# A change to a kernel

A Trainium2 kernel in raw Bass. Each change is traced through the code before it is run; then its result is given, and at the end why.

## The inputs

From the reference program:

~~~python
kernel_name = 'mk_vit_tower_d1_tok_img512_r4_8607b3'
~~~

The reference program's inputs, by name, type and shape:

~~~text
x: float32 [128, 3, 64, 64]
L0_tok_w: float32 [128, 768]
L0_tok_b: float32 [128]
L0_attn_qkv_w: float32 [384, 128]
L0_attn_proj_w: float32 [128, 128]
L0_attn_proj_b: float32 [128]
L0_ffn_router_w: float32 [128, 8]
L0_ffn_router_b: float32 [8]
L0_ffn_Wi: float32 [8, 128, 512]
L0_ffn_Wh: float32 [8, 128, 512]
L0_ffn_b: float32 [8, 512]
L0_ffn_Wo: float32 [8, 128, 128]
L0_ffn_bo: float32 [8, 128]
~~~

## The kernel

This version passes the check below. Parts that the changes do not touch are left out, as marked.

~~~python
from contextlib import ExitStack
import concourse.bass as bass
from concourse import mybir
ALU = mybir.AluOpType
ACT = mybir.ActivationFunctionType
AX_X = mybir.AxisListType.X
F32 = mybir.dt.float32
F16 = mybir.dt.float16
I32 = mybir.dt.int32
P = 128
IMAGES = 128
PATCHES = 16
TOKENS = IMAGES * PATCHES
KCH = 6
HEADS, DH = 8, 16
EXPERTS, TOPK = 8, 2
GATES = 4 * P
ROW_TILES = 4
SUPER = ROW_TILES * P
NSUPER = TOKENS // SUPER
TILES = NSUPER * ROW_TILES
STREAMS = 2
ROUNDS = NSUPER // STREAMS
LN_EPS = 1e-5
RSQRT_GUESS = float(0x5F3759DF)
NEWTON = 3
BIG = 3.0e38
TINY = 2.0 ** -100
W_TOP = 1024.0
EXPONENT = 0x7F800000
TWICE_BIAS = float(254 << 23)
IN_HI, IN_LO, HID_HI, HID_LO = range(4)
SEQ = EXPERTS * TOPK * PATCHES
HALF = SEQ // 2
UNROLL = P // PATCHES
BODIES = IMAGES // UNROLL
C_IDENT = 0
C_BAND = 128
C_OWN = 160
C_RANK = 166
C_COLS = 174
def vit_moe_lstm_kernel(nc, patches, tok_w, tok_b, qkv_w, proj_w, proj_b, router_w, router_b,
                        w_in, w_hid, gate_b, w_out, out_b, consts, out):
    with ExitStack() as ctx:
        def sb(name, shape, dt=F32):
            return ctx.enter_context(nc.sbuf_tensor(name, shape, dt))
        def sem(name):
            return ctx.enter_context(nc.semaphore(name))
        quads = [ctx.enter_context(nc.psum_tensor(f"quad{z}", [P, 4, 512], F32)) for z in range(2)]
        gate_bank = [[quads[0][:, 2 * g + par, :] for par in range(2)] for g in range(2)]
        turned = [quads[1][:, g, 0:P] for g in range(2)]
        yT_bank, y_bank = (quads[1][:, 2 + n, 0:P] for n in range(2))
        cst = sb("cst", [P, C_COLS])
# ... lines 54 to 77 left out
        B = []
# ... lines 79 to 97 left out
        xm = sb("xm", [P, 2, 2, SEQ], F16)
        h16 = sb("h16", [P, 2, 2, SEQ], F16)
        hs = sb("hs", [P, 2, SEQ])
        gt = work[:, 0:12 * P].rearrange("p (g n) -> p g n", g=2)
# ... lines 102 to 108 left out
        scr_c = nc.dram_tensor("scr_c", [IMAGES, 16, PATCHES], F32).ap()
        scr_m = nc.dram_tensor("scr_m", [IMAGES, 16, PATCHES], F16).ap()
        names = """const_in w_small_in w_out_in stage_in stage_free diff_ready top_ready top_done prep_done w_ready
            xT_ready zeroed xm_ready ones_ready passed dve_done tok_w_in routed gap_ready gexp_ready ck_ready yT_psum yT_ready y_psum y_ready y_out""".split()
        S = {n: sem(n) for n in names}
        names = """patches_in patches_first embedded hT_ready h1_tr h1_ready xn_ready xn_tr xnT_ready qkv_ready q_copied v_copied
            kx_ready scores_ready split_ready shifted exp_ready p_ready ax_ready axT_ready heads_ready oT_ready proj_ready h2_ready
            xn2_ready xn2_tr xn2T_ready xT_hi xT_lo router_ready ck_tr ckT_ready
            gates_ready ifg_ready o_ready c_ready thc_ready state_ready tr_ready h_ready hid_ready low_ready hc_done mixed m_in c_in prod_ready
            scr_stored""".split()
        pair = {n: [sem(f"{n}{z}") for z in range(2)] for n in names}
# ... lines 120 to 123 left out
        def _(sp):
            def load_patches(z, i):
                tokens = bass.ds((i * STREAMS + z) * SUPER, SUPER)
                for chunks, arrived in ((slice(0, KCH // 2), "patches_first"), (slice(KCH // 2, KCH), "patches_in")):
                    sp.dma_start(B[z]["pt"][:, chunks, :], patches_v[:, chunks, tokens]
                                 ).then_inc(pair[arrived][z], 16)
# ... lines 130 to 139 left out
            def load_expert(e):
                for dst, src in ((stage[1:P, 0, :], w_in[bass.ds(e, 1), 1:P, :]),
                                 (stage[0:1, 0, :], gate_b[bass.ds(e, 1), :].unsqueeze(1)),
                                 (stage[:, 1, :], w_hid[bass.ds(e, 1), :, :])):
                    sp.dma_start(dst, src.rearrange("e p n -> (e p) n")).then_inc(S["stage_in"], 16)
                sp.dma_start(stage[1:P, 2, :], w_in[bass.ds(e, 1), 0, :].rearrange("e n -> (e n)")
                             .partition_broadcast(P - 1)).then_inc(S["stage_in"], 16)
# ... lines 147 to 156 left out
            def load_masks(n, half):
                src = scr_m[bass.ds(2 * n, 2), :, :].rearrange("s k b -> (s k b)")
                sp.dma_start(mst[1:P, half, :], src.partition_broadcast(P - 1)).then_inc(pair["m_in"][half], 16)
            def load_weights(n, half):
                src = scr_c[bass.ds(2 * n, 2), :, :].rearrange("s k b -> (s k b)")
                sp.dma_start(cst_s[:, half, :], src.partition_broadcast(P)).then_inc(pair["c_in"][half], 16)
            def store_tile(t, n):
                sp.wait_ge(S["y_ready"], n)
                sp.sem_inc(S["passed"])
                sp.dma_start(out_v[:, bass.ds(t, 1), :], h2[:, bass.ds(t, 1), :]).then_inc(S["y_out"], 16)
            def store_routing(n):
                z, window = n % STREAMS, slice(n * SUPER, (n + 1) * SUPER)
                sp.wait_ge(pair["ckT_ready"][z], n // STREAMS + 1)
                for scr, src in ((scr_m, maskT[16:32, window]), (scr_c, ckT[0:16, window])):
                    sp.dma_start(scr[bass.ds(n * 32, 32), :, :].rearrange("s k b -> k s b"),
                                 src.rearrange("k (s b) -> k s b", b=PATCHES)).then_inc(pair["scr_stored"][z], 16)
# ... lines 173 to 181 left out
            for z in range(STREAMS):
                sp.wait_ge(pair["scr_stored"][z], 32 * ROUNDS)
            def steps(j, first, last):
                for u in range(0, UNROLL, 4):
                    if last and u == UNROLL - 4:
                        break
                    s, n = j * UNROLL + u, j * (UNROLL // 2) + (u // 2 + 2)
                    sp.wait_ge(S["xm_ready"], s + 2)
                    load_masks(n, 0)
                    sp.wait_ge(S["xm_ready"], s + 4)
                    load_masks(n + 1, 1)
                    sp.wait_ge(pair["hc_done"][1], s + 2 + 2)
                    sp.sem_inc(S["passed"])
                    load_weights(n, 0)
                    sp.wait_ge(pair["hc_done"][1], s + 4 + 2)
                    sp.sem_inc(S["passed"])
                    load_weights(n + 1, 1)
                if not first:
                    store_tile(j - 1, j + 1)
            steps(0, True, False)
# ... lines 202 to 207 left out
        def _(pe):
            def tiles(z, bank):
                return [quads[z][:, bank, t * P:(t + 1) * P] for t in range(ROW_TILES)]
            def turn_rows(z, bank, rows, ready):
                for t in range(ROW_TILES):
                    m = pe.transpose(tiles(z, bank)[t], rows[t], ident)
                m.then_inc(pair[ready][z], 1)
            def embed(z, i):
                for c in range(KCH):
                    if c % (KCH // 2) == 0:
                        pe.wait_ge(pair["patches_in" if c else "patches_first"][z], (i + 1) * 16)
                    m = pe.matmul(quads[z][:, 0, :], tokw[:, c, :], B[z]["pt"][:, c, :],
                                  start=c == 0, stop=c == KCH - 1)
                m.then_inc(pair["embedded"][z], 1)
            def warm_up(z, times):
                for _ in range(times):
                    pe.matmul(quads[z][:, 2, :], tokw[:, 0, :], tokw[:, 1:5, :], start=True, stop=True)
# ... lines 225 to 229 left out
            def attention(i, last):
# ... lines 231 to 245 left out
                for z in range(STREAMS):
# ... lines 247 to 258 left out
                    m.then_inc(pair["scores_ready"][z], 1)
                if not last:
                    pe.wait_ge(pair["split_ready"][0], i + 1)
                    embed(0, i + 1)
# ... lines 263 to 268 left out
                for z in range(STREAMS):
                    vt, axT = B[z]["vt"], B[z]["axT"].rearrange("p (r q) -> p r q", q=32)
                    if not last:
                        pe.wait_ge(pair["hT_ready"][z], i + 2)
                    pe.wait_ge(pair["axT_ready"][z], i + 1)
# ... lines 274 to 276 left out
                            for c in range(4):
                                b0 = c * 8 + t * 2
                                m = pe.matmul(quads[z][32 * c:32 * c + 32, j, t * 64:(t + 1) * 64],
                                              vt[32 * j:32 * j + 32, t, 32 * c:32 * c + 32],
                                              axT[32 * j:32 * j + 32, b0:b0 + 2, :], start=True, stop=True)
                    m.then_inc(pair["heads_ready"][z], 1)
                for z in range(STREAMS):
                    pe.wait_ge(pair["oT_ready"][z], i + 1)
                    for t in range(ROW_TILES):
                        m = pe.matmul(tiles(z, 0)[t], B[z]["oT"][:, t * P:(t + 1) * P], projw[:, :],
                                      start=True, stop=True)
                    m.then_inc(pair["proj_ready"][z], 1)
                for z in range(STREAMS):
                    pe.wait_ge(pair["xn2_ready"][z], i + 1)
                    turn_rows(z, 1, [B[z]["xn"][:, t, :] for t in range(ROW_TILES)], "xn2_tr")
                for z in range(STREAMS):
                    pe.wait_ge(pair["xn2T_ready"][z], i + 1)
                    for t in range(ROW_TILES):
                        m = pe.matmul(quads[z][:, 2, t * EXPERTS:(t + 1) * EXPERTS],
                                      B[z]["xnT"][:, t * P:(t + 1) * P], rw_sb[:, :], start=True, stop=True)
                    m.then_inc(pair["router_ready"][z], 1)
            with pe.Fori(0, ROUNDS - 1) as i:
                attention(i, False)
            attention(ROUNDS - 1, True)
            pe.wait_ge(S["ck_ready"], 1)
            for n in range(NSUPER):
                z, bank = n % STREAMS, 2 + n // STREAMS
                for t in range(ROW_TILES):
                    m = pe.transpose(tiles(z, bank)[t][0:4 * EXPERTS, :], ck[:, n * ROW_TILES + t, :], ident)
                m.then_inc(pair["ck_tr"][z], 1)
            def gates(g, par):
                return gate_bank[g][par]
            def from_inputs(g, s, par, passes=range(3)):
                pe.wait_ge(S["xm_ready"], s + 1)
                for n in passes:
                    part, w = ((0, IN_HI), (0, IN_LO), (1, IN_HI))[n]
                    for q in range(4):
                        e = 4 * g + q
                        pe.matmul(gates(g, par)[32 * q:32 * q + 32], xm[:, par, part, 32 * e:32 * e + 32],
                                  w16[:, e, w, :], start=n == 0, stop=False)
            def from_hidden(g, s, par, passes=range(3)):
                for n in passes:
                    part, w = ((0, HID_HI), (0, HID_LO), (1, HID_HI))[n]
                    if n == 0:
                        pe.wait_ge(pair["h_ready"][g], s + 1)
                    if n == 2:
                        pe.wait_ge(pair["low_ready"][g], s + 1)
                    for q in range(4):
                        e = 4 * g + q
                        m = pe.matmul(gates(g, par)[32 * q:32 * q + 32], h16[:, 1 - par, part, 32 * e:32 * e + 32],
                                      w16[:, e, w, :], start=False, stop=n == 2)
                if n == 2:
                    m.then_inc(pair["gates_ready"][g], 1)
            def turn(g, s):
                pe.wait_ge(pair["state_ready"][g], s + 1)
                pe.transpose(turned[g], state[:, g, :], ident).then_inc(pair["tr_ready"][g], 1)
            pe.wait_ge(S["w_ready"], 1)
            pe.wait_ge(S["zeroed"], 1)
            for z in range(STREAMS):
                pe.wait_ge(pair["ckT_ready"][z], ROUNDS)
            from_inputs(0, 0, 0)
            from_inputs(1, 0, 0)
            from_hidden(0, 0, 0)
            def output(t, operands):
                tokens = bass.ds(t * P, P)
                for n in operands:
                    if n == 0:
                        pe.wait_ge(S["yT_ready"], t + 1)
                        for g in range(2):
                            pe.wait_ge(pair["mixed"][g], t * UNROLL + (UNROLL + 1))
                        pe.matmul(yT_bank, bo2[:, :], ckT[0:2 * EXPERTS, tokens], start=True, stop=False)
                    else:
                        m = pe.matmul(yT_bank, wo[:, n - 1, :], mix[:, n - 1, tokens], start=False, stop=n == EXPERTS)
                if EXPERTS in operands:
                    m.then_inc(S["yT_psum"], 1)
            def turn_output(t):
                pe.wait_ge(S["yT_ready"], t + 2)
                pe.wait_ge(S["y_ready"], t + 1)
                pe.transpose(y_bank, yT, ident).then_inc(S["y_psum"], 1)
            OUTPUT_AT = [(), (0, 1), (2,), (3,), (4,), (5,), (6, 7, 8), ()]
            def steps(j, first, last):
                for u in range(UNROLL):
                    s, par = j * UNROLL + u, u % 2
                    end = last and u == UNROLL - 1
                    if not end:
                        from_inputs(0, s + 1, 1 - par, (0,))
                    if u or not first:
                        turn(1, s - 1)
                    if not first:
                        output(j - 1, OUTPUT_AT[u])
                        if u == UNROLL - 1:
                            turn_output(j - 1)
                    if not end:
                        from_inputs(0, s + 1, 1 - par, (1, 2))
                    from_hidden(1, s, par)
                    if not end:
                        from_inputs(1, s + 1, 1 - par, (0,))
                    turn(0, s)
                    if not end:
                        from_inputs(1, s + 1, 1 - par, (1, 2))
                        from_hidden(0, s + 1, 1 - par)
                if last:
                    turn(1, IMAGES - 1)
            steps(0, True, False)
            with pe.Fori(1, BODIES - 1) as j:
                steps(j, False, False)
            steps(BODIES - 1, False, True)
            output(BODIES - 1, range(EXPERTS + 1))
            turn_output(BODIES - 1)
        @block.scalar
        def _(act):
            def copy(z, i, after, dst, bank, ready):
                act.wait_ge(pair[after][z], i + 1)
                act.activation(dst, quads[z][:, bank, :], ACT.Copy).then_inc(pair[ready][z], 1)
            def own_head(z, dst, src, n, scale=C_OWN):
                return act.activation(dst, src, ACT.Identity, scale=cst[:, scale + n:scale + n + 1])
            act.wait_ge(S["w_small_in"], 16 * 6)
            act.wait_ge(S["const_in"], 16)
            def embedding(z, i):
                act.wait_ge(pair["embedded"][z], i + 1)
                act.activation(B[z]["hT"], quads[z][:, 0, :], ACT.Identity, bias=tokb[:, 0:1]
                               ).then_inc(pair["hT_ready"][z], 1)
            for z in range(STREAMS):
                embedding(z, 0)
            def attention(i, last):
                for z in range(STREAMS):
                    copy(z, i, "h1_tr", B[z]["h1_f"], 1, "h1_ready")
                for z in range(STREAMS):
                    copy(z, i, "xn_tr", B[z]["xnT"], 2, "xnT_ready")
                for z in range(STREAMS):
                    act.wait_ge(pair["qkv_ready"][z], i + 1)
                    own_head(z, B[z]["kx"][:, 0, :], quads[z][:, 1, :], 0)
                    own_head(z, B[z]["kx"][:, 1, :], quads[z][:, 1, :], 1).then_inc(pair["kx_ready"][z], 1)
                for z in range(STREAMS):
                    act.wait_ge(pair["scores_ready"][z], i + 1)
                    s_all = quads[z][:, :, 0:256].rearrange("p c (r i k) -> p c r i k", i=2, k=PATCHES)
                    for n, dst in enumerate(("s_b", "s_e")):
                        ins = own_head(z, B[z][dst].rearrange("p (c r k) -> p c r k", c=4, k=PATCHES),
                                       s_all[:, :, :, n, :], n + 2)
                    ins.then_inc(pair["split_ready"][z], 1)
                for w in range(2):
                    for z in range(STREAMS):
                        act.wait_ge(pair["shifted"][z], i * 2 + (w + 1))
                        act.activation(B[z]["s_e"], B[z]["s_b"], ACT.Exp).then_inc(pair["exp_ready"][z], 1)
                    if w == 0 and not last:
                        embedding(0, i + 1)
                for z in range(STREAMS):
                    act.wait_ge(pair["p_ready"][z], i + 1)
                    for n in range(2):
                        ins = own_head(z, B[z]["ax"].rearrange("p (r k) -> p r k", k=32)
                                       [:, :, n * PATCHES:(n + 1) * PATCHES],
                                       B[z]["s_p"].rearrange("p (r k) -> p r k", k=PATCHES), n + 2)
                    ins.then_inc(pair["ax_ready"][z], 1)
                if not last:
                    embedding(1, i + 1)
                for z in range(STREAMS):
                    act.wait_ge(pair["h2_ready"][z], i + 1)
                    act.activation(h2[:, bass.ds((i * STREAMS + z) * ROW_TILES, ROW_TILES), :], B[z]["h1"], ACT.Copy)
                for z in range(STREAMS):
                    copy(z, i, "xn2_tr", B[z]["xnT"], 1, "xn2T_ready")
                    act.wait_ge(pair["xn2T_ready"][z], i + 1)
                    act.activation(xT[:, 0, bass.ds((i * STREAMS + z) * SUPER, SUPER)], B[z]["xnT"], ACT.Copy
                                   ).then_inc(pair["xT_hi"][z], 1)
            with act.Fori(0, ROUNDS - 1) as i:
                attention(i, False)
            attention(ROUNDS - 1, True)
            act.wait_ge(S["gap_ready"], 1)
            act.activation(rt[:, 7, :], rt[:, 6, :], ACT.Exp).then_inc(S["gexp_ready"], 1)
            for n in range(NSUPER):
                z, bank, window = n % STREAMS, 2 + n // STREAMS, slice(n * SUPER, (n + 1) * SUPER)
                act.wait_ge(pair["ck_tr"][z], n // STREAMS + 1)
                act.activation(maskT[0:32, window], quads[z][0:32, bank, :], ACT.Copy)
                act.activation(ckT[:, window], quads[z][0:32, bank, :], ACT.Copy).then_inc(pair["ckT_ready"][z], 1)
            def gate_tanh(g, s, par, gates, ready):
                if ready == "ifg_ready":
                    act.wait_ge(pair["gates_ready"][g], s + 1)
                act.activation(gt[:, g, gates], gate_bank[g][par][:, gates], ACT.Tanh, scale=unscale[:, g:g + 1]
                               ).then_inc(pair[ready][g], 1)
            def cell_tanh(g, s):
                act.wait_ge(pair["c_ready"][g], s + 1)
                act.activation(thc[:, g, :], gt[:, g, 4 * P:5 * P], ACT.Tanh, scale=0.5
                               ).then_inc(pair["thc_ready"][g], 1)
            def state_high(g, s, par):
                act.wait_ge(pair["tr_ready"][g], s + 1)
                act.activation(h16[:, par, 0, g * HALF:(g + 1) * HALF], turned[g], ACT.Copy
                               ).then_inc(pair["h_ready"][g], 1)
            def state_whole(g, s, par):
                act.wait_ge(pair["hc_done"][g], s + 1)
                act.activation(hs[:, par, g * HALF:(g + 1) * HALF], turned[g], ACT.Copy
                               ).then_inc(pair["hid_ready"][g], 1)
            IFG, O = slice(0, 3 * P), slice(3 * P, 4 * P)
            act.wait_ge(S["w_ready"], 1)
            gate_tanh(0, 0, 0, IFG, "ifg_ready")
            def copy_output(t):
                act.wait_ge(S["yT_psum"], t + 1)
                act.activation(yT, yT_bank, ACT.Copy).then_inc(S["yT_ready"], 1)
            def steps(j, first, last):
                for u in range(UNROLL):
                    s, par = j * UNROLL + u, u % 2
                    if u or not first:
                        state_high(1, s - 1, 1 - par)
                    if u or not first:
                        state_whole(1, s - 1, 1 - par)
                    gate_tanh(0, s, par, O, "o_ready")
                    if u == UNROLL - 1 and not first:
                        copy_output(j - 1)
                    cell_tanh(0, s)
                    gate_tanh(1, s, par, IFG, "ifg_ready")
                    state_high(0, s, par)
                    state_whole(0, s, par)
                    gate_tanh(1, s, par, O, "o_ready")
                    cell_tanh(1, s)
                    if not (last and u == UNROLL - 1):
                        gate_tanh(0, s + 1, 1 - par, IFG, "ifg_ready")
                if last:
                    state_high(1, IMAGES - 1, 1)
                    state_whole(1, IMAGES - 1, 1)
            steps(0, True, False)
            with act.Fori(1, BODIES - 1) as j:
                steps(j, False, False)
            steps(BODIES - 1, False, True)
            copy_output(BODIES - 1)
        @block.vector
        def _(dve):
            LINKS = 86
            dve.wait_ge(S["const_in"], 16)
            dve.wait_ge(S["w_small_in"], 16 * 6)
            def weights_top(e):
                dve.wait_ge(S["diff_ready"], e + 1)
                power, minus_inverse, top = (scl[:, n:n + 1] for n in (0, 1, 8))
                chain = (lambda: dve.tensor_reduce(top, stage[:, 0:2, :].rearrange("p a n -> p (a n)"), AX_X, ALU.max,
                                                   apply_absolute_value=True),
                         lambda: dve.tensor_scalar(top, top, TINY, None, ALU.max),
                         lambda: dve.tensor_scalar(power.bitcast(I32), top.bitcast(I32), EXPONENT, None,
                                                   ALU.bitwise_and),
                         lambda: dve.tensor_scalar(top.bitcast(I32), power.bitcast(I32), -1.0, TWICE_BIAS,
                                                   ALU.mult, ALU.add),
                         lambda: dve.tensor_scalar(minus_inverse, top, -1.0, None, ALU.mult))
                for m, op in enumerate(chain):
                    if m < len(chain) - 1:
                        op().then_inc(S["top_done"], 1)
                        dve.wait_ge(S["top_done"], e * (len(chain) - 1) + (m + 1))
                    else:
                        op().then_inc(S["top_ready"], 1)
            TOPS = 4
            def attention(i, last):
                count, before = [0], [None, None]
                def one(z, op, after=None, times=(1, 1), ready=None):
                    if before[z] is not None:
                        done, per_round, n = before[z]
                        dve.wait_ge(done, i * per_round + n)
                    if after is not None:
                        dve.wait_ge(pair[after][z], i * times[0] + times[1])
                    ins = op(z)
                    if ready is not None:
                        before[z] = (pair[ready][z], times[0], times[1])
                        ins.then_inc(pair[ready][z], 1)
                    else:
                        count[0] += 1
                        before[z] = (S["dve_done"], LINKS, count[0])
                        ins.then_inc(S["dve_done"], 1)
                def both(op, after=None, times=(1, 1), ready=None):
                    for z in range(STREAMS):
                        one(z, op, after, times, ready)
                def joint(op, waits=True):
                    if waits:
                        done, per_round, n = before[1]
                        dve.wait_ge(done, i * per_round + n)
                    count[0] += 1
                    before[0] = before[1] = (S["dve_done"], LINKS, count[0])
                    op().then_inc(S["dve_done"], 1)
                def tt(out, a, b, op):
                    return dve.tensor_tensor(out, a, b, op)
                def ts(out, a, s1, s2, op0, op1=None):
                    if op1 is None:
                        return dve.tensor_scalar(out, a, s1, None, op0)
                    return dve.tensor_scalar(out, a, s1, s2, op0, op1)
                def stt(out, a, s1, b, op0, op1):
                    return dve.scalar_tensor_tensor(out=out, in0=a, scalar=s1, in1=b, op0=op0, op1=op1)
                def small(z, n, width=ROW_TILES):
                    return st[:, z, n, 0:width]
                def layernorm(src, after, ready, src_op=None):
                    for z in range(STREAMS):
                        if src_op is not None:
                            one(z, src_op, after, ready="h2_ready")
                            dve.wait_ge(pair["h2_ready"][z], i + 1)
                        elif after is not None:
                            dve.wait_ge(pair[after][z], i + 1)
                        for t in range(ROW_TILES):
                            count[0] += 1
                            dve.bn_stats(bn[:, z, t, :], B[z][src][:, t, :]).then_inc(S["dve_done"], 1)
                        before[z] = (S["dve_done"], LINKS, count[0])
                    even, odd, m2 = bn[:, :, :, 1], bn[:, :, :, 4], (bn[:, :, :, 2], bn[:, :, :, 5])
                    total, delta, var, y, t = (st[:, :, n, 0:ROW_TILES] for n in (0, 1, 3, 4, 5))
                    joint(lambda: tt(delta, even, odd, ALU.subtract))
                    joint(lambda: tt(var, *m2, ALU.add), False)
                    joint(lambda: tt(total, even, odd, ALU.add), False)
                    joint(lambda: stt(delta, delta, 0.25 * P, delta, ALU.mult, ALU.mult))
                    joint(lambda: ts(total, total, 0.5, None, ALU.mult), False)
                    joint(lambda: tt(var, delta, var, ALU.add))
                    joint(lambda: ts(var, var, 1.0 / P, LN_EPS, ALU.mult, ALU.add))
                    joint(lambda: ts(sti[:, :, :], var.bitcast(I32), 1, None, ALU.logical_shift_right))
# ... lines 579 to 590 left out
                def keys(a):
                    return a.rearrange("p (r k) -> p r k", k=PATCHES)
                def per_row(z, n):
                    return small(z, n, 32).unsqueeze(2).to_broadcast([P, 32, PATCHES])
                def own_col(n):
                    return cst[:, C_OWN + n:C_OWN + n + 1]
# ... lines 597 to 603 left out
                def shift(z, w):
                    band = cst[:, C_BAND + w * PATCHES:C_BAND + (w + 1) * PATCHES] \
                        .unsqueeze(1).to_broadcast([P, 32, PATCHES])
                    one(z, lambda z: tt(keys(B[z]["s_b"]), keys(B[z]["s_a"]), band, ALU.add))
                    one(z, lambda z: dve.tensor_reduce(small(z, 0, 32), keys(B[z]["s_b"]), AX_X, ALU.max))
                    one(z, lambda z: tt(keys(B[z]["s_b"]), keys(B[z]["s_b"]), per_row(z, 0), ALU.subtract),
                        None, (2, w + 1), "shifted")
# ... lines 611 to 613 left out
                for w in range(2):
# ... lines 615 to 618 left out
                    both(lambda z: tt(keys(B[z][dst]), keys(B[z]["s_e"]), per_row(z, 2), ALU.mult))
                    if w == 0 and not last:
                        weights_top(i * TOPS + 2)
                    if w == 0:
# ... lines 623 to 627 left out
                def parts(z, j):
                    return (quads[z][:, j, 0:256].rearrange("p (t h q) -> p t h q", t=4, h=2),
                            B[z]["oT"].rearrange("p (t j q) -> p t j q", t=4, j=4)[:, :, j, :])
# ... lines 631 to 639 left out
                        ins = stt(own, heads[:, :, 1, :], own_col(5), own, ALU.mult, ALU.add)
                    ins.then_inc(pair["oT_ready"][z], 1)
                    before[z] = (pair["oT_ready"][z], 1, 1)
                layernorm("h1", "proj_ready", "xn2_ready",
                          lambda z: tt(B[z]["h1_f"], B[z]["h1_f"], quads[z][:, 0, :], ALU.add))
                weights_top(i * TOPS + (3 if last else 4))
                for_all = lambda z: bass.ds((i * STREAMS + z) * SUPER, SUPER)
                both(lambda z: tt(xT[:, 1, for_all(z)], B[z]["xnT"], xT[:, 0, for_all(z)], ALU.subtract), "xT_hi",
                     ready="xT_lo")
                both(lambda z: tt(lg[:, LOGITS, bass.ds((i * STREAMS + z) * ROW_TILES, ROW_TILES)],
                                  quads[z][:, 2, 0:32].rearrange("p (t e) -> p t e", e=EXPERTS),
                                  rb_sb[:, :].unsqueeze(1).to_broadcast([P, ROW_TILES, EXPERTS]), ALU.add),
                     "router_ready")
                assert last or count[0] == LINKS, count[0]
            LOGITS, SCORE, FIRST, SECOND, REST, EQUAL = range(6)
            weights_top(0)
            with dve.Fori(0, ROUNDS - 1) as i:
                attention(i, False)
            attention(ROUNDS - 1, True)
            chained = [0]
            def chain(ins):
                chained[0] += 1
                ins.then_inc(S["routed"], 1)
                dve.wait_ge(S["routed"], chained[0])
            def cols(n):
                return rt[:, n, :].unsqueeze(2).to_broadcast([P, TILES, EXPERTS])
            rank = cst[:, C_RANK:C_RANK + EXPERTS].unsqueeze(1).to_broadcast([P, TILES, EXPERTS])
            dve.wait_ge(S["dve_done"], ROUNDS * LINKS)
            for n, (src, hot) in enumerate(((LOGITS, FIRST), (REST, SECOND))):
                chain(dve.tensor_reduce(rt[:, n, :], lg[:, src], AX_X, ALU.max))
                chain(dve.tensor_tensor(lg[:, EQUAL], lg[:, src], cols(n), ALU.is_equal))
                chain(dve.tensor_tensor(lg[:, SCORE], lg[:, EQUAL], rank, ALU.mult))
                chain(dve.tensor_reduce(rt[:, 2, :], lg[:, SCORE], AX_X, ALU.max))
                chain(dve.tensor_tensor(lg[:, hot], lg[:, SCORE], cols(2), ALU.is_equal))
                if n == 0:
                    chain(dve.scalar_tensor_tensor(out=lg[:, REST], in0=lg[:, FIRST], scalar=-BIG,
                                                   in1=lg[:, LOGITS], op0=ALU.mult, op1=ALU.add))
            dve.tensor_tensor(rt[:, 6, :], rt[:, 1, :], rt[:, 0, :], ALU.subtract).then_inc(S["gap_ready"], 1)
            def choice(k, rows):
                return ck[:, :, rows:rows + 16].rearrange("p t (e k) -> p t e k", k=2)[:, :, :, k]
            for k, hot in enumerate((FIRST, SECOND)):
                chain(dve.tensor_copy(choice(k, 16), lg[:, hot]))
            dve.wait_ge(S["gexp_ready"], 1)
            chain(dve.tensor_scalar(rt[:, 3, :], rt[:, 7, :], 1.0, None, ALU.add))
            chain(dve.reciprocal(rt[:, 4, :], rt[:, 3, :]))
            chain(dve.tensor_tensor(rt[:, 5, :], rt[:, 7, :], rt[:, 4, :], ALU.mult))
            for k, hot in enumerate((FIRST, SECOND)):
                chain(dve.scalar_tensor_tensor(out=choice(k, 0), in0=lg[:, hot], scalar=0.5, in1=cols(4 + k),
                                               op0=ALU.mult, op1=ALU.mult))
            dve.sem_inc(S["ck_ready"])
            for z in range(STREAMS):
                dve.wait_ge(pair["xT_lo"][z], ROUNDS)
            dve.memset(xT[0:1, 0, :], 1.0).then_inc(S["xT_ready"], 1)
            dve.memset(xT[0:1, 1, :], 0.0).then_inc(S["xT_ready"], 1)
            dve.memset(gt[:, :, 4 * P:], 0.0).then_inc(S["zeroed"], 1)
            dve.memset(h16[:, :, 0, 0:HALF], 0.0).then_inc(pair["h_ready"][0], 1)
            dve.memset(h16[:, :, 0, HALF:], 0.0).then_inc(pair["h_ready"][1], 1)
            for g in range(2):
                dve.memset(h16[:, :, 1, g * HALF:(g + 1) * HALF], 0.0).then_inc(pair["low_ready"][g], 1)
            dve.memset(prod[:, 0, 0:P], 0.0).then_inc(S["y_ready"], 1)
            dve.memset(yT, 0.0).then_inc(S["yT_ready"], 1)
            dve.wait_ge(S["zeroed"], 1)
            dve.wait_ge(S["y_ready"], 1)
            dve.wait_ge(S["yT_ready"], 1)
            for g in range(2):
                dve.wait_ge(pair["h_ready"][g], 1)
                dve.wait_ge(pair["low_ready"][g], 1)
            def products(g, s):
                dve.wait_ge(pair["ifg_ready"][g], s + 1)
                dve.scalar_tensor_tensor(out=prod[:, g, :].rearrange("p (a u) -> p a u", u=P),
                                         in0=gt[:, g, 0:2 * P].rearrange("p (a u) -> p a u", u=P), scalar=1.0,
                                         in1=gt[:, g, 2 * P:].rearrange("p (a u) -> p a u", a=2)[:, :, 0:P],
                                         op0=ALU.add, op1=ALU.mult).then_inc(pair["prod_ready"][g], 1)
            def cell(g, s):
                dve.wait_ge(pair["prod_ready"][g], s + 1)
                dve.scalar_tensor_tensor(out=gt[:, g, 4 * P:5 * P], in0=prod[:, g, P:], scalar=0.5,
                                         in1=prod[:, g, 0:P], op0=ALU.mult, op1=ALU.add
                                         ).then_inc(pair["c_ready"][g], 1)
            def cols(g):
                return slice(g * HALF, (g + 1) * HALF)
            def new_state(g, s):
                dve.wait_ge(pair["o_ready"][g], s + 1)
                dve.wait_ge(pair["thc_ready"][g], s + 1)
                dve.scalar_tensor_tensor(out=state[:, g, :], in0=gt[:, g, 3 * P:4 * P], scalar=1.0,
                                         in1=thc[:, g, :], op0=ALU.add, op1=ALU.mult
                                         ).then_inc(pair["state_ready"][g], 1)
            def state_low(g, s, par):
                dve.wait_ge(pair["h_ready"][g], s + 2)
                dve.wait_ge(pair["hid_ready"][g], s + 1)
                dve.tensor_tensor(h16[:, par, 1, cols(g)], hs[:, par, cols(g)], h16[:, par, 0, cols(g)],
                                  ALU.subtract).then_inc(pair["low_ready"][g], 1)
            def masked_input(s, par, half, in_half, count):
                dve.wait_ge(pair["m_in"][half], count)
                x_s = xT[:, :, bass.ds(s * PATCHES, PATCHES)].unsqueeze(2).to_broadcast([P, 2, 16, PATCHES])
                m_s = mst[:, half, in_half * SEQ:(in_half + 1) * SEQ].unsqueeze(1).to_broadcast([P, 2, SEQ])
                dve.tensor_tensor(xm[:, par, :, :].rearrange("p a (k b) -> p a k b", b=PATCHES), x_s,
                                   m_s.rearrange("p a (k b) -> p a k b", b=PATCHES), ALU.mult
                                   ).then_inc(S["xm_ready"], 1)
            dve.wait_ge(S["xT_ready"], 2)
            dve.wait_ge(S["ones_ready"], 5)
            masked_input(0, 0, 0, 0, 16)
            masked_input(1, 1, 0, 1, 16)
            def add_output(t):
                dve.wait_ge(S["y_psum"], t + 1)
                row = h2[:, bass.ds(t, 1), :]
                dve.tensor_tensor(row, y_bank.unsqueeze(1), row, ALU.add).then_inc(S["y_ready"], 1)
            def steps(j, first, last):
                for u in range(UNROLL):
                    s, par = j * UNROLL + u, u % 2
                    products(0, s)
                    if u or not first:
                        state_low(1, s - 1, 1 - par)
                    cell(0, s)
                    if u < UNROLL - 2 or not last:
                        n = u // 2 + 1
                        masked_input(s + 2, par, n % 2, par, j * (16 * UNROLL // 4) + (n // 2 + 1) * 16)
                    new_state(0, s)
                    products(1, s)
                    state_low(0, s, par)
                    cell(1, s)
                    new_state(1, s)
                if last:
                    state_low(1, IMAGES - 1, 1)
                if not first:
                    add_output(j - 1)
            steps(0, True, False)
            with dve.Fori(1, BODIES - 1) as j:
                steps(j, False, False)
            steps(BODIES - 1, False, True)
            add_output(BODIES - 1)
        @block.gpsimd
        def _(pool):
            for g in range(2):
                pool.memset(hs[:, g, :], 0.0).then_inc(pair["hc_done"][g], 2)
                pool.memset(hc[:, g * HALF:(g + 1) * HALF], 0.0).then_inc(pair["mixed"][g], 1)
            pool.memset(mst[0:1, :, :], 1.0).then_inc(S["ones_ready"], 1)
            pool.memset(scl[:, 7:8], 1.0 / W_TOP).then_inc(S["ones_ready"], 1)
            pool.memset(scl[:, 6:7], -W_TOP).then_inc(S["ones_ready"], 1)
            pool.memset(stage[0:1, 2, :], 0.0).then_inc(S["ones_ready"], 1)
            pool.memset(scl[:, 9:10], 0.0).then_inc(S["ones_ready"], 1)
            pool.wait_ge(S["ones_ready"], 5)
            STEPS = 9
            with pool.Fori(0, EXPERTS) as e:
                count = [0]
                def step(ins):
                    count[0] += 1
                    ins.then_inc(S["prep_done"], 1)
                    pool.wait_ge(S["prep_done"], e * STEPS + count[0])
                    pool.sem_inc(S["passed"])
                pool.wait_ge(S["stage_in"], (e + 1) * 64)
                pool.sem_inc(S["passed"])
                both, top = stage[:, 0:2, :], [scl[:, n:n + 1] for n in range(8)]
                zero2 = scl[:, 9:10].unsqueeze(2).to_broadcast([P, 2, GATES])
                step(pool.tensor_tensor(stage[:, 0, :], stage[:, 0, :], stage[:, 2, :], ALU.subtract))
                pool.sem_inc(S["diff_ready"])
                pool.wait_ge(S["top_ready"], e + 1)
                pool.sem_inc(S["passed"])
                step(pool.partition_all_reduce(scl[:, 2:4], scl[:, 0:2], P, bass.bass_isa.ReduceOp.max))
                step(pool.tensor_tensor(unscale8[:, bass.ds(e, 1)], top[2], top[7], ALU.mult))
                step(pool.tensor_tensor(top[5], top[6], top[3], ALU.mult))
                step(pool.tensor_scalar(stage[:, 0, :], stage[:, 0, :], top[5], 0.5, ALU.mult, ALU.mult))
                step(pool.tensor_scalar(stage[:, 1, :], stage[:, 1, :], top[5], 0.25, ALU.mult, ALU.mult))
                cell_gate = stage[:, 0:2, 2 * P:3 * P]
                step(pool.tensor_scalar(cell_gate, cell_gate, 2.0, None, ALU.mult))
                high, low = (w16[:, bass.ds(e, 1), n::2, :].rearrange("p e a n -> p (e a) n") for n in range(2))
                step(pool.tensor_tensor(high, both, zero2, ALU.add))
                step(pool.tensor_tensor(low, both, high, ALU.subtract))
                pool.sem_inc(S["stage_free"])
                assert count[0] == STEPS
            for e in range(EXPERTS):
                q = slice(32 * (e % 4), 32 * (e % 4) + 32)
                pool.tensor_copy(unscale[q, e // 4:e // 4 + 1], unscale8[q, e:e + 1]).then_inc(S["ones_ready"], 1)
            pool.wait_ge(S["w_out_in"], 32)
            pool.tensor_scalar(bo2[:, :], bo2[:, :], 2.0, None, ALU.mult).then_inc(S["ones_ready"], 1)
            pool.wait_ge(S["ones_ready"], 5 + EXPERTS + 1)
            pool.memset(scl[:, 0:1], 0.0).then_inc(S["w_ready"], 1)
            def weighted_state(g, s, par, half, in_half, count):
                cols = slice(g * HALF, (g + 1) * HALF)
                if g == 0:
                    pool.wait_ge(pair["c_in"][half], count)
                pool.wait_ge(pair["hid_ready"][g], s + 1)
                pool.wait_ge(pair["mixed"][g], s + 1)
                pool.tensor_tensor(hc[:, cols], hs[:, par, cols],
                                   cst_s[:, half, in_half * SEQ + g * HALF:in_half * SEQ + (g + 1) * HALF],
                                   ALU.mult).then_inc(pair["hc_done"][g], 1)
                pool.wait_ge(pair["hc_done"][g], s + 1 + 2)
                by_choice = hc[:, cols].rearrange("p (e k b) -> p e k b", k=2, b=PATCHES)
                pool.tensor_tensor(mix[:, 4 * g:4 * g + 4, bass.ds(s * PATCHES, PATCHES)], by_choice[:, :, 0, :],
                                   by_choice[:, :, 1, :], ALU.add).then_inc(pair["mixed"][g], 1)
            def steps(j, last):
                for u in range(UNROLL):
                    s, par = j * UNROLL + u, u % 2
                    for g in range(2):
                        weighted_state(g, s, par, u // 2 % 2, par, j * (16 * UNROLL // 4) + (u // 4 + 1) * 16)
            with pool.Fori(0, BODIES - 1) as j:
                steps(j, False)
            steps(BODIES - 1, True)
def kernel(x, L0_tok_w, L0_tok_b, L0_attn_qkv_w, L0_attn_proj_w, L0_attn_proj_b, L0_ffn_router_w,
           L0_ffn_router_b, L0_ffn_Wi, L0_ffn_Wh, L0_ffn_b, L0_ffn_Wo, L0_ffn_bo):
    import numpy as _np
    import concourse.bacc as _bacc
    from concourse import mybir as _mybir
    from concourse.bass_utils import run_bass_kernel_spmd as _run
    consts = _np.zeros((P, C_COLS), _np.float32)
    consts[:, C_IDENT:C_IDENT + P] = _np.eye(P, dtype=_np.float32)
    q = _np.arange(P)[:, None] % PATCHES
    k = _np.arange(PATCHES)[None, :]
    for w, size in enumerate((9, 17)):
        consts[:, C_BAND + w * PATCHES:C_BAND + (w + 1) * PATCHES] = _np.where(abs(q - k) <= size // 2, 0.0, -BIG)
# ... lines 849 to 854 left out
    side = 4
    patches = a(x).reshape(IMAGES, 3, side, 16, side, 16).transpose(1, 3, 5, 0, 2, 4).reshape(KCH * P, TOKENS)
    laid = [
        ("patches", patches),
# ... lines 859 to 874 left out
    for name, arr in laid:
        arr = _np.ascontiguousarray(arr)
        arrays[f"in_{name}_dram"] = arr
        args.append(nc.dram_tensor(f"in_{name}_dram", arr.shape, _mybir.dt.from_np(arr.dtype),
                                   kind="ExternalInput").ap())
    args.append(nc.dram_tensor("out_dram", (TOKENS, P), _mybir.dt.float32, kind="ExternalOutput").ap())
    vit_moe_lstm_kernel(nc, *args)
    r = _run(nc, [arrays], core_ids=[0])
    return r.results[0]["out_dram"].reshape(IMAGES, PATCHES, P)
~~~

## The check

Each version is built for the chip and then run in the instruction-level simulator with its race detector on. The run must end, and the outputs must be finite and agree with the reference within bounds. A version can fail by a data race, a semaphore race, a deadlock, NaN or inf, wrong values, a read of memory that it has not written, or a refusal by the build. The simulator fills memory that was never written with NaN and refuses most reads of bytes that still belong to an earlier tile. The race detector takes semaphore waits and drains, with what follows from them, as order. Queue order serves between TensorE's matmuls and transposes, except in the row-tile case below; on another engine it does not order a compute instruction's write after an earlier compute instruction's read, whatever the distance. It also counts as data races, when nothing orders them, two engines on one PSUM bank and 32-partition quadrant, reads included; two matmuls from different row tiles of one tiling mode into one bank and quadrant; and two Pool instructions in which different Q7 cores both read or both write the same 16 partitions, the cores being counted from each operand's start partition. A wait on an engine's compute instruction covers its earlier compute instructions. Most reads of SBUF or PSUM bytes last written under another tensor's name are refused, padding included.

## Change 1, to the kernel above

~~~diff
--- before.py
+++ after.py
@@ -360,18 +360,18 @@
                     end = last and u == UNROLL - 1
                     if not end:
                         from_inputs(0, s + 1, 1 - par, (0,))
+                    if not first:
+                        output(j - 1, OUTPUT_AT[u])
                     if u or not first:
                         turn(1, s - 1)
-                    if not first:
-                        output(j - 1, OUTPUT_AT[u])
-                        if u == UNROLL - 1:
-                            turn_output(j - 1)
                     if not end:
                         from_inputs(0, s + 1, 1 - par, (1, 2))
                     from_hidden(1, s, par)
                     if not end:
                         from_inputs(1, s + 1, 1 - par, (0,))
                     turn(0, s)
+                    if u == UNROLL - 1 and not first:
+                        turn_output(j - 1)
                     if not end:
                         from_inputs(1, s + 1, 1 - par, (1, 2))
                         from_hidden(0, s + 1, 1 - par)
@@ -456,11 +456,8 @@
                 act.wait_ge(pair["c_ready"][g], s + 1)
                 act.activation(thc[:, g, :], gt[:, g, 4 * P:5 * P], ACT.Tanh, scale=0.5
                                ).then_inc(pair["thc_ready"][g], 1)
-            def state_high(g, s, par):
-                act.wait_ge(pair["tr_ready"][g], s + 1)
-                act.activation(h16[:, par, 0, g * HALF:(g + 1) * HALF], turned[g], ACT.Copy
-                               ).then_inc(pair["h_ready"][g], 1)
             def state_whole(g, s, par):
+                act.wait_ge(pair["h_ready"][g], s + 2)
                 act.wait_ge(pair["hc_done"][g], s + 1)
                 act.activation(hs[:, par, g * HALF:(g + 1) * HALF], turned[g], ACT.Copy
                                ).then_inc(pair["hid_ready"][g], 1)
@@ -474,22 +471,18 @@
                 for u in range(UNROLL):
                     s, par = j * UNROLL + u, u % 2
                     if u or not first:
-                        state_high(1, s - 1, 1 - par)
-                    if u or not first:
                         state_whole(1, s - 1, 1 - par)
                     gate_tanh(0, s, par, O, "o_ready")
                     if u == UNROLL - 1 and not first:
                         copy_output(j - 1)
                     cell_tanh(0, s)
                     gate_tanh(1, s, par, IFG, "ifg_ready")
-                    state_high(0, s, par)
                     state_whole(0, s, par)
                     gate_tanh(1, s, par, O, "o_ready")
                     cell_tanh(1, s)
                     if not (last and u == UNROLL - 1):
                         gate_tanh(0, s + 1, 1 - par, IFG, "ifg_ready")
                 if last:
-                    state_high(1, IMAGES - 1, 1)
                     state_whole(1, IMAGES - 1, 1)
             steps(0, True, False)
             with act.Fori(1, BODIES - 1) as j:
@@ -723,6 +716,9 @@
                 dve.scalar_tensor_tensor(out=state[:, g, :], in0=gt[:, g, 3 * P:4 * P], scalar=1.0,
                                          in1=thc[:, g, :], op0=ALU.add, op1=ALU.mult
                                          ).then_inc(pair["state_ready"][g], 1)
+            def state_high(g, s, par):
+                dve.wait_ge(pair["tr_ready"][g], s + 1)
+                dve.tensor_copy(h16[:, par, 0, cols(g)], turned[g]).then_inc(pair["h_ready"][g], 1)
             def state_low(g, s, par):
                 dve.wait_ge(pair["h_ready"][g], s + 2)
                 dve.wait_ge(pair["hid_ready"][g], s + 1)
@@ -746,19 +742,23 @@
             def steps(j, first, last):
                 for u in range(UNROLL):
                     s, par = j * UNROLL + u, u % 2
+                    if u or not first:
+                        state_high(1, s - 1, 1 - par)
                     products(0, s)
+                    cell(0, s)
                     if u or not first:
                         state_low(1, s - 1, 1 - par)
-                    cell(0, s)
                     if u < UNROLL - 2 or not last:
                         n = u // 2 + 1
                         masked_input(s + 2, par, n % 2, par, j * (16 * UNROLL // 4) + (n // 2 + 1) * 16)
                     new_state(0, s)
+                    state_high(0, s, par)
                     products(1, s)
+                    cell(1, s)
                     state_low(0, s, par)
-                    cell(1, s)
                     new_state(1, s)
                 if last:
+                    state_high(1, IMAGES - 1, 1)
                     state_low(1, IMAGES - 1, 1)
                 if not first:
                     add_output(j - 1)
~~~

### Trace

1. Hunks in order.
- PE `steps`: `output(j - 1, OUTPUT_AT[u])` moves ahead of `turn(1, s - 1)`; `turn_output` moves behind `turn(0, s)` (quad 1 banks 2 and 3; `yT_ready`, `y_ready`, `y_psum`).
- ACT: `state_high` is removed with its `tr_ready` wait; `state_whole` gains `h_ready[g] >= s + 2`.
- ACT `steps`: three `state_high` calls go.
- DVE: a new `state_high`, a `tensor_copy` from `turned[g]` (quad 1 bank g) into `h16[:, par, 0, cols(g)]`, incrementing `h_ready`.
- DVE `steps`: `state_high` calls enter; each `cell` moves ahead of the `state_low` of the other group.

2. Legality of the copy. PSUM fp32 [128,128] is read and SBUF fp16 [128,128] is written; VectorE may read PSUM, per the Trainium skill's PSUM page, and the fp16 output is not in PSUM. `cols(g)` is redefined as a slice before `new_state`, so the closure gets the slice. It replaces an ACT Copy of the same values, and `hs - h16` still takes whatever remains.

3. Can DVE and ACT read bank g of quad 1 together? For s=0, g=0: PE's transpose sets `tr_ready[0]` to 1, DVE waits 1, copies, and raises `h_ready[0]` from 1 (memset) to 2. ACT waits `s + 2` = 2. For s=127 the wait is 129, met only by the 128th copy. The two reads are serial, and ACT inherits PE's write through DVE's wait.

4. Can PE overwrite `turned[g]` under either reader? `turn(g, s+1)` waits `state_ready[g] >= s+2`, from `new_state(g, s+1)`. That waited `thc_ready[g] >= s+2`, whose `cell_tanh(g, s+1)` is behind `state_whole(g, s)` on ACT. The DVE copy is earlier than that `new_state`, and the wait covers it. Both readers are finished.

5. Is the new DVE write of `h16` ordered after old reads? `state_high(g,s)` writes slot s%2, read by `state_low(g,s-2)` on DVE and `from_hidden(g,s-1)` on PE. Queue order alone is no help on DVE. `state_low(g,s-2)` raises `low_ready` to s; `from_hidden(g,s-1)` waits s at n=2; `turn(g,s)` follows on PE; `tr_ready >= s+1` closes the loop. At s=2: low 2, hidden step 1 waits 2, turn 2 gives 3. The low half written by `state_low(g,s)` has the same cover.

6. Waits lost on ACT with `tr_ready`. `state_whole(g,s)` overwrites `hs` read by `state_low(g,s-2)`: `h_ready >= s+2` is a later DVE increment, so it covers this. Pool's read is covered by `hc_done >= s+1`. Gate O and `thc` overwrites after `new_state(g,s-1)` are covered by `state_whole(g,s-1)`'s `h_ready` wait. `state[:, g]` is rewritten only after DVE itself waited `tr_ready` for the previous turn.

7. DVE reorder. `cell(0,s)` waits `prod_ready`, which orders it behind `products` for both `prod` and the `gt` cell column. `masked_input(s+2)` still follows `products(0,s)`, whose `ifg_ready` chain passes `from_hidden(0,s)`, issued after both `from_inputs` of s. Its xm overwrite holds.

8. Does DVE blocking on its own copies close a cycle? In step s: `turn(1,s-1)` needs `new_state(1,s-1)` from the previous step; copy; ACT whole; `products(0,s)` and `cell` need gates from the previous PE step; `state_low(1,s-1)` frees `from_hidden(1,s)`; `new_state(0,s)` frees `turn(0,s)`; copy; products 1; `state_low(0,s)` frees `from_hidden(0,s+1)`. Each needs only earlier items.

9. Does `output` before `turn` stall? At s=8j+1 it waits `mixed >= 8j+1`, that is Pool's image 8j-1 (s'+2). That needs `hid_ready[1] >= 8j`, from `turn(1,8j-1)`, issued at u=0 where `OUTPUT_AT` is empty. Middle trip j=8: `mixed` 65, image 63, turned at step 64; the output is at step 65. Pool's weights for image 63 were loaded by SP's u=0 round of body 7, whose waits are older. No cycle.

10. `turn_output(j-1)` at u=7 needs `yT_ready >= j+1` from `copy_output`, which needs `yT_psum` from u=6 and sits before `cell_tanh(0,s)`; `y_ready >= j` comes from the previous body. DVE's `add_output` closes the body after `new_state(1,s)`, so it meets `y_psum`. `yT` is rewritten only after a later `yT_psum`, behind this transpose. In the tail, `state_high(1,127)` feeds `state_whole`, then `mixed` 129, then the final output.

11. Gate banks: `from_inputs(1,s+1,(0,))` overwrites the bank read at s-1, and `turn(1,s-1)` still precedes it with `o_ready` behind its wait.

12. No fault remains among the printed lines; parts of `attention` are left out but untouched. The riskiest access is DVE's read of `turned[g]` beside ACT's, closed by `act.wait_ge(pair["h_ready"][g], s + 2)`. The forecast is a pass.

Verdict before the run: it passes the check (chance of passing: 93 in 100).

### Result

The version passed the check.

## Why change 1 passed

A near version deadlocked:

~~~text
DeadlockException: Deadlock detected!
simulate(): machine quiescent with 8 timeline(s) still parked — deadlock:
  Core 0: PE waits for ACT, ACT waits for DVE, DVE waits for PE.
  The program has branches, so an instruction said to be still to come may never run.
  Core 0: PE is stuck at I-2042 (EventSemaphore, just before kernel.py:355): yT_ready (Sem122) is 1 and must be >= 2. ACT I-2964 (Activation, kernel.py:469) would add 1, but comes 3 instructions after I-2960, where ACT is stuck; 2 more instructions would add to it.
[cut]
~~~

From that version to this one:

~~~diff
--- before.py
+++ after.py
@@ -363,6 +363,4 @@
                     if not first:
                         output(j - 1, OUTPUT_AT[u])
-                        if u == UNROLL - 1:
-                            turn_output(j - 1)
                     if u or not first:
                         turn(1, s - 1)
@@ -373,4 +371,6 @@
                         from_inputs(1, s + 1, 1 - par, (0,))
                     turn(0, s)
+                    if u == UNROLL - 1 and not first:
+                        turn_output(j - 1)
                     if not end:
                         from_inputs(1, s + 1, 1 - par, (1, 2))
~~~

The dangerous point is the wait of `turn_output` at `u == UNROLL - 1`. It needs `yT_ready` at `t + 2`, raised by ACT's `copy_output(j - 1)`. On ACT that copy follows `state_whole(1, s - 1, 1 - par)`, which now waits `h_ready[1]` for DVE's `state_high(1, s - 1, ...)`, which waits for PE's `turn(1, s - 1)`.

The near version ran `turn_output(j - 1)` before `turn(1, s - 1)`. The message shows PE stuck at `yT_ready` 1, needing 2 (body 1, t = 0), and the cycle PE, ACT, DVE, PE. ACT is stuck at I-2960, before the copy I-2964, likely in that `state_whole`; the message does not name DVE's wait.

Here `turn_output(j - 1)` stands after `turn(0, s)`. `turn(1, s - 1)` is already issued, and `turn(0, s)` needs `new_state(0, s)`, hence `cell_tanh(0, s)`, which ACT issues after `copy_output`. The rule comes from the code: in-order queues whose waits form a ring never proceed.

The moved PSUM read is kept safe by `act.wait_ge(pair["h_ready"][g], s + 2)`, which puts ACT's read of `turned[g]` after DVE's.

On a chip. No chip run of this version is shown, and a pass in the simulator leaves that open.

The trace in hindsight. The forecast was right. Step 10 bears on it: it placed `copy_output` before `cell_tanh(0,s)`. It did not state that `turn(1, s - 1)` must come first, though step 8 lists the turn-copy-whole chain.

Step 10 is false for the first trip: `y_ready >= j` "comes from the previous body". In body 1 it needs 1, which the memset of `prod` gives; body 0 has no `add_output`. From body 2 on the words hold.

The other counts hold: `h_ready` 129, `mixed` 65 and 129, and hidden step 1 waiting for 2. The pass settles steps 8 and 9 on cycles and steps 3 to 7 and 11 on races, for the simulator only. Step 12 notes the left-out parts of `attention`, which the change does not touch.

To carry over. When a copy moves from one engine's queue to another and a third engine's waits move past it, follow each moved wait back to its incrementing instruction and list what stands ahead of that instruction on its queue; none of it may need something issued after the wait.
